# A change to a kernel

A Trainium2 kernel in raw Bass. Each change is traced through the code before it is run; then its result is given, and at the end why.

## The inputs

The reference program's inputs, by name, type and shape:

~~~text
x: float32 [12500, 32]
src: int32 [412500]
dst: int32 [412500]
edge_type_86: int32 [412500]
L0_gnn_attn_w: float32 [64]
L1_gnn_weight: float32 [16, 32, 32]
L1_gnn_w_comp: float32 [86, 16]
L1_gnn_self_loop_weight: float32 [32, 32]
L1_gnn_A1_w: float32 [32, 32]
L1_gnn_A1_b: float32 [32]
L1_gnn_A2_w: float32 [32, 32]
L1_gnn_A2_b: float32 [32]
L1_gnn_rel_emb: float32 [86, 32]
~~~

## The kernel

This version passes the check below. Parts that the changes do not touch are left out, as marked.

~~~python
from contextlib import ExitStack
import concourse.bass as bass
from concourse import mybir
fp32 = mybir.dt.float32
bf16 = mybir.dt.bfloat16
u32 = mybir.dt.uint32
ALU = mybir.AluOpType
ACT = mybir.ActivationFunctionType
AX = mybir.AxisListType
P = 128
N, D, E = 12500, 32, 412500
RELS, BASES = 86, 16
J = 98
NP = P * J
K = 62
GROUPS = 52
T = K * GROUPS
EP = P * T
EB = 512
NEB = EP // EB
SB = 14
SH = SB // 2
PAIRS = GROUPS // 2
F0 = D + 2
W0 = D + 3
RP = RELS // 2
HD = D // 2
W1 = D + 1 + HD
CN = 2 * D + RELS
JC = 2 * GROUPS
CHUNKS = 7
TB = 3
JQ = J // CHUNKS
WC = RELS * D + CN
PB = 512 // D
BIG = 1.0e38
FAR = 4.0e6
SLOPE = 0.01
EPS = 1e-5
assert E <= EP and T * (P - 1) < E and N <= NP and EP % EB == 0 and J % SB == 0
class Order:
    def __init__(self, engine, sem):
        self.engine, self.sem, self.base, self.count, self.per = engine, sem, 0, 0, None
    def done(self, ins):
        ins.then_inc(self.sem, 1)
        self.count += 1
        self.engine.wait_ge(self.sem, self.base + self.count)
    def enter(self, iteration, per):
        self.start, self.per = self.count, per
        self.base, self.count = self.start + iteration * per, 0
    def leave(self, iterations):
        assert self.count == self.per, (self.count, self.per)
        self.base, self.count = 0, self.start + iterations * self.per
def build(nc, x, src, dst, etype, attn_w, weight, w_comp, self_w, a1_w, a1_b, a2_w, a2_b, rel_emb, out):
    def dram(name, shape, dt=fp32):
        return nc.dram_tensor(name, shape, dt, kind="Internal").ap()
    src_d = dram("src_padded", (EP, 1), u32)
    row_d = dram("row_of_edge", (EP, 1), u32)
# ... lines 59 to 61 left out
    end_d = dram("end_of_node", (1 + NP,))
    feat0_d = dram("layer0_rows", (NP, F0))
    sdst_d = dram("dst_scores", (NP, 1))
    z0_d = dram("dst_score_at_starts", (EP, 1))
# ... lines 66 to 71 left out
    with ExitStack() as ctx:
        def sb(name, shape, dt=fp32):
            return ctx.enter_context(nc.sbuf_tensor(name, shape, dt))
        def sem(name):
            return ctx.enter_context(nc.semaphore(name))
        cont = sb("same_dst_as_before", [P, T])
        sdst_e = sb("dst_score_of_edge", [P, JC * D])
        curr = sdst_e[:, :].rearrange("p (j c) -> p j c", c=D)
        xt = sb("x_nodes", [P, J, D])
        h = sb("h_nodes", [P, J, D])
        agg = sb("aggregate_nodes", [P, J, W0])
        yhat = agg[:, :, :].rearrange("p j c -> p (j c)")[:, 0:J * D].rearrange("p (j c) -> p j c", c=D)
        zeros = sb("zeros", [P, K * D // 2])
        wall = sb("weights", [D + 1, WC])
        wlow = sb("weights_low", [D + 1, WC], bf16)
        wa = sb("weights_a", [P, WC], bf16)
        wb = sb("weights_b", [P, WC], bf16)
# ... lines 89 to 99 left out
        nid = sb("node_id", [P, J])
# ... lines 101 to 103 left out
        end = sb("end", [P, J])
# ... lines 105 to 108 left out
        scat = sb("start_index", [P, J], u32)
        last = sb("last_edge_index", [P, J], u32)
        srclast = sb("src_of_last_edge", [P, J], u32)
        idx = sb("edge_row_index", [P, 2, K], u32)
        one = sb("chunk_scalars", [P, 16])
        first_u = sb("first_dst_index", [P, 1], u32)
        cedge_u = sb("first_segment_end_index", [P, 1], u32)
        cbase_u = sb("chunk_base_u", [P, 1], u32)
# ... lines 117 to 120 left out
        cin = sb("carry_in", [P, 3, D + 1])
        cfix = sb("carry_fixed", [P, W0])
        cnb = sb("carry_back", [P, 2, D + 1])
        AW = 25800
        arena = sb("arena", [P, AW])
        def view(at, shape, dt=None):
            n = 1
            for s in shape:
                n *= s
            assert at + n <= AW
            v = arena[:, at:at + n]
            if dt is not None:
                v = v.bitcast(dt)
                shape = shape[:-1] + [shape[-1] * (2 if dt == bf16 else 1)]
            if len(shape) == 2:
                v = v.rearrange("p (a b) -> p a b", b=shape[1])
            if len(shape) == 3:
                v = v.rearrange("p (a b c) -> p a b c", b=shape[1], c=shape[2])
            return v
        place_at = [0]
        def take(shape, dt=None):
            v = view(place_at[0], shape, dt)
            n = 1
            for size in shape:
                n *= size
            place_at[0] += n
            return v
        srci, eti, dsti, dstf = (view(i * T, [T], dt) for i, dt in enumerate((u32, u32, u32, None)))
        samples = view(4 * T, [NEB])
        junk = sdst_e[:, 0:T]
        blocks = view(4 * T + NEB, [SB, EB])
        par = view(4 * T + NEB, [T, 2])
        rowi = eti
        z0 = view(0, [T])
        place_at[0] = 0
        g0 = view(4 * T + NEB + SB * EB, [2, K, F0])
        r0 = take([2, K, W0])
        b0 = take([K, D + 1])
        e0 = take([K])
        el0 = take([K])
# ... lines 161 to 164 left out
        x0 = take([2 * K])
# ... lines 166 to 190 left out
        cT = take([2, P])
        ct1 = take([2 * P])
        cn1 = take([P])
        ps = ctx.enter_context(nc.psum_tensor("ps", [P, 8, 512], fp32))
        s_in = sem("s_in")
        s_x = sem("s_x")
        s_w = sem("s_w")
        s_pool_init = sem("s_pool_init")
        s_set = sem("s_set")
        s_v = sem("s_v")
# ... lines 201 to 207 left out
        s_kblk = sem("s_kblk")
        s_blk = [sem(f"s_blk{i}") for i in range(2)]
        s_blk_used = sem("s_blk_used")
        s_end = sem("s_end")
        s_end_d = sem("s_end_d")
        s_start = sem("s_start")
# ... lines 214 to 216 left out
        s_sq = sem("s_sq")
        s_sdst = sem("s_sdst")
        s_sdst_d = sem("s_sdst_d")
        s_feat0 = sem("s_feat0")
        s_feat0_d = sem("s_feat0_d")
        s_zero_d = sem("s_zero_d")
        s_zero1_d = sem("s_zero1_d")
        s_z0_d = sem("s_z0_d")
        s_z0 = sem("s_z0")
        s_y0init = sem("s_y0init")
        s_idx0 = [sem(f"s_idx0_{i}") for i in range(2)]
        s_g0 = [sem(f"s_g0_{i}") for i in range(2)]
        s_g0_free = sem("s_g0_free")
        s_d0 = sem("s_d0")
        s_x0 = sem("s_x0")
        s_r0 = sem("s_r0")
        s_r0_d = [sem(f"s_r0_d{i}") for i in range(2)]
        s_r0_free = sem("s_r0_free")
        s_cin = sem("s_cin")
        s_ct = sem("s_ct")
# ... lines 237 to 246 left out
        s_wparts = sem("s_wparts")
# ... lines 248 to 254 left out
        s_wrel = sem("s_wrel")
# ... lines 256 to 284 left out
        SEG = -(-J // CHUNKS // TB) * TB
        SEGS = [SEG] * (CHUNKS - 1) + [J - SEG * (CHUNKS - 1)]
# ... lines 287 to 290 left out
        def edges(ap, lo, hi):
            return ap[lo * T:hi * T].rearrange("(p t) -> p t", t=T)
        def nodes(ap, lo, hi):
            return ap[lo * J:hi * J, :].rearrange("(p j) c -> p j c", j=J)
        def spread(ap, shape):
            return ap.unsqueeze(len(ap.shape)).to_broadcast(shape)
        block = ctx.enter_context(nc.Block())
        @block.sync
        def _(sp):
# ... lines 300 to 312 left out
            src_c = src_d.rearrange("(p t) c -> p (t c)", t=T)
            sp.dma_start(src_c, srci).then_inc(s_src_d, 16)
            sp.wait_ge(s_src_d, 16)
            for b in range(2):
                sp.dma_start(idx[:, b, :], src_c[:, b * K:(b + 1) * K]).then_inc(s_idx0[b], 16)
            sp.wait_ge(s_feat0, 1)
            sp.dma_start(feat0_d.rearrange("(p j) c -> p j c", j=J), agg[:, :, 0:F0]).then_inc(s_feat0_d, 16)
            sp.wait_ge(s_sdst, 1)
            sp.dma_start(sdst_d.rearrange("(p j) c -> p (j c)", j=J), small[:, :]).then_inc(s_sdst_d, 16)
            sp.wait_ge(s_dstf, 1)
# ... lines 323 to 330 left out
            sp.wait_ge(s_last_d, 16)
            sp.dma_start(samples, last_d.partition_broadcast(P)).then_inc(s_samples, 16)
            sp.wait_ge(s_set, 2)
            sp.dma_start(basis.rearrange("b (i o) -> b i o", o=D), weight).then_inc(s_w, 16)
            sp.dma_start(comp_t[:, :], w_comp.rearrange("r b -> b r"), allow_slow_non_contiguous=True)\
                .then_inc(s_w, 16)
            sp.dma_start(rel_t[:, :], rel_emb.rearrange("r a -> a r"), allow_slow_non_contiguous=True) \
                .then_inc(s_w, 16)
            sp.dma_start(a1b[:, 0:D], a1_w).then_inc(s_w, 16)
            sp.dma_start(a1b[:, D:D + 1], a1_b.rearrange("(a b) -> a b", b=1)).then_inc(s_w, 16)
            sp.dma_start(wself[:, :], self_w).then_inc(s_w, 16)
            for i, (w, bias) in enumerate(((a1_w, a1_b), (a2_w, a2_b))):
                at = RELS * D + i * D
                sp.dma_start(wall[0:D, at:at + D], w.rearrange("o i -> i o"), allow_slow_non_contiguous=True) \
                    .then_inc(s_w, 16)
                sp.dma_start(wall[D:D + 1, at:at + D], bias.rearrange("(a b) -> a b", a=1)).then_inc(s_w, 16)
            quarter = T // 4
            for i in range(4):
                sp.dma_start(z0_d.rearrange("(p t) c -> p (t c)", t=T)[:, i * quarter:(i + 1) * quarter],
                             zeros[:, 0:quarter]).then_inc(s_zero_d, 16)
            sp.wait_ge(s_row, 1)
            sp.dma_start(row_d.rearrange("(p t) c -> p (t c)", t=T), rowi).then_inc(s_index_d, 16)
            sp.dma_start(odd_d.rearrange("(p t) c -> p t c", t=T), par).then_inc(s_index_d, 16)
            sp.dma_start(end_d[0:1].rearrange("(a b) -> a b", a=1), zeros[0:1, 0:1]).then_inc(s_end_d, 16)
            sp.wait_ge(s_wparts, 1)
            high, middle, low = wa, wb, wlow
            for i, part in enumerate((high, middle, low)):
                sp.dma_start(wbias[i:i + 1, :], part[D:D + 1, RELS * D:WC]).then_inc(s_wplaced, 16)
            sp.wait_ge(s_wplaced, 48)
            for to, parts in ((wa, (middle, low, high)), (wb, (low, high, middle))):
                for i, part in enumerate(parts):
                    sp.dma_start(to[(i + 1) * D:(i + 2) * D, :], part[0:D, :]).then_inc(s_wplaced, 16)
            sp.wait_ge(s_end, 1)
            sp.dma_start(end_d[1:1 + NP].rearrange("(p j) -> p j", j=J), end[:, :]).then_inc(s_end_d, 16)
            sp.wait_ge(s_end_d, 32)
            sp.dma_start(start[:, :], end_d[0:NP].rearrange("(p j) -> p j", j=J)).then_inc(s_start, 16)
            row_c = row_d.rearrange("(p t) c -> p (t c)", t=T)
            sp.wait_ge(s_z0_d, 16 * J)
            sp.dma_start(z0, z0_d.rearrange("(p t) c -> p (t c)", t=T)).then_inc(s_z0, 16)
            z1_h = z1_d.rearrange("(p k t) c -> p k (t c)", p=P, t=K // 2)
            r0_c = r0_d.rearrange("(p t) c -> p t c", t=T)
            def store0(b, g, turn):
                sp.wait_ge(s_r0, g + 1)
                sp.dma_start(r0_c[:, bass.ds(g * K, K), :], r0[:, b, :, :]).then_inc(s_r0_d[b], 16)
                sp.wait_ge(s_r0_d[b], 16 * turn)
                sp.sem_inc(s_r0_free, 1)
                sp.dma_start(z1_h[:, bass.ds(g * 2, 2), :], zeros[:, :].unsqueeze(1).to_broadcast([P, 2, K * D // 2])) \
                    .then_inc(s_zero1_d, 16)
            with sp.Fori(0, PAIRS - 1) as it:
                for b in range(2):
                    store0(b, 2 * it + b, it + 1)
                    sp.dma_start(idx[:, b, :], src_c[:, bass.ds((2 * it + b + 2) * K, K)]).then_inc(s_idx0[b], 16)
            for b in range(2):
                store0(b, GROUPS - 2 + b, PAIRS)
            for b in range(2):
                sp.wait_ge(s_g0[b], 16 * K * PAIRS)
                sp.dma_start(idx[:, b, :], row_c[:, b * K:(b + 1) * K]).then_inc(s_idx1[b], 16)
            t_j = table_d.rearrange("(p j r) c -> p j (r c)", j=J, r=RP)
            def store_table(b, n):
                sp.wait_ge(s_ev_act, 6 * n + 12)
                sp.wait_ge(s_ev_dve, 4 * n + 8)
                sp.dma_start(t_j[:, bass.ds(n, 1), :].rearrange("p a c -> p (a c)"),
                             tb[:, b, :, :].rearrange("p r c -> p (r c)")).then_inc(s_tb[b], 16)
# ... lines 394 to 408 left out
            def load1(b, at):
                sp.dma_start(z1[:, b, :, :], z1_c[:, bass.ds(at, K), :]).then_inc(s_z1[b], 16)
            def load_odd(b, at):
                sp.dma_start(odd[:, b, :], odd_c[:, bass.ds(at * 2, 2 * K)]).then_inc(s_odd[b], 16)
            def store1(b, g, turn):
                sp.wait_ge(s_r1, g + 1)
                sp.dma_start(r1_c[:, bass.ds(g * K, K), :], r1[:, b, :, :]).then_inc(s_r1_d[b], 16)
                sp.wait_ge(s_r1_d[b], 16 * turn)
                sp.sem_inc(s_r1_free, 1)
# ... lines 418 to 420 left out
            with sp.Fori(0, PAIRS - 1) as it:
                for b in range(2):
                    sp.wait_ge(s_g1[b], 16 * K * (it + 1))
                    sp.dma_start(idx[:, b, :], row_c[:, bass.ds((2 * it + b + 2) * K, K)]).then_inc(s_idx1[b], 16)
                    sp.wait_ge(s_lg, 2 * it + b + 1)
                    load1(b, (2 * it + b + 2) * K)
# ... lines 427 to 443 left out
            sp.wait_ge(s_out_d, stores * 16)
            sp.wait_ge(s_zero1_d, 16 * GROUPS)
            sp.wait_ge(s_feat0_d, 16)
            sp.wait_ge(s_sdst_d, 16)
            sp.wait_ge(s_h1_d, 16)
# ... lines 449 to 451 left out
        def _(pool):
            def gather(tile, table, index, done):
                pool.indirect_dma_start(tile, None, table, bass.IndirectOffsetOnAxis(ap=index, axis=0)) \
                    .then_inc(done, 16)
# ... lines 456 to 459 left out
            pool.affine_select(out=ident[:, :], in_=ident[:, :], compare_op=ALU.not_equal, fill=1.0,
                               base=0, pattern=[[-1, P]], channel_multiplier=1).then_inc(s_pool_init, 1)
            pool.wait_ge(s_feat0_d, 16)
            for b in range(2):
                pool.wait_ge(s_idx0[b], 16)
                for k in range(K):
                    gather(g0[:, b, k, :], feat0_d, idx[:, b, k:k + 1], s_g0[b])
            pool.wait_ge(s_kblk, 1)
            pool.wait_ge(s_dst_d, 16)
            pool.wait_ge(s_index_d, 32)
            dst_b = dst_d.rearrange("(k e) c -> k (e c)", e=EB)
            for j in range(J):
                if j % SH == 0 and j >= SB:
                    pool.wait_ge(s_blk_used, j // SH - 1)
                gather(blocks[:, j % SB, :], dst_b, kblk[:, j:j + 1], s_blk[j // SH % 2])
            pool.wait_ge(s_nodeidx, 1)
            pool.wait_ge(s_zero_d, 64)
            pool.wait_ge(s_sdst_d, 16)
            gather(y0init, sdst_d, first_u[:, 0:1], s_y0init)
            for j in range(J):
                pool.indirect_dma_start(z0_d, bass.IndirectOffsetOnAxis(ap=scat[:, j:j + 1], axis=0),
                                        small[:, j:j + 1], None, bounds_check=EP - 1, oob_is_err=False) \
                    .then_inc(s_z0_d, 16)
            with pool.Fori(1, PAIRS) as it:
                for b in range(2):
                    pool.wait_ge(s_idx0[b], 16 * (it + 1))
                    pool.wait_ge(s_g0_free, 2 * it + b - 1)
                    pool.nop(nofuse=True)
                    for k in range(K):
                        gather(g0[:, b, k, :], feat0_d, idx[:, b, k:k + 1], s_g0[b])
            def fix(rows, width, all_stored, turn):
                pool.wait_ge(all_stored, GROUPS + 2)
                gather(crow[:, 0:width], rows, cedge_u[:, 0:1], s_crow)
                pool.wait_ge(s_cfix, turn)
                pool.indirect_dma_start(rows, bass.IndirectOffsetOnAxis(ap=cedge_u[:, 0:1], axis=0),
                                        cfix[:, 0:width], None).then_inc(s_cfix_d, 16)
                pool.wait_ge(s_cfix_d, 16 * turn)
            fix(r0_d, W0, s_r0_free, 1)
            for j in range(J):
                gather(agg[:, j, :], r0_d, last[:, j:j + 1], s_agg0[j // JQ])
            pool.wait_ge(s_zero1_d, 16 * GROUPS)
            for j in range(J):
                if j == SEG * (CHUNKS - 2):
# ... lines 503 to 522 left out
        @block.scalar
        def _(act):
            act.wait_ge(s_sqrt_in, 1)
            act.activation(curr[:, 0:J, :], agg[:, :, 0:D], ACT.Square).then_inc(s_sq, 1)
            act.wait_ge(s_sqrt_in, 2)
            act.activation(rstd[:, :], small[:, :], ACT.Sqrt).then_inc(s_sqrt, 1)
            act.wait_ge(s_pool_init, 4)
# ... lines 530 to 532 left out
            for q in range(0, D, per):
                n = min(per, D - q)
                act.activation(wall[0:D, 0:RELS * D].rearrange("i (r o) -> i o r", o=D)[:, q:q + n, :],
                               ps[0:D, q // per, 0:n * RELS].rearrange("i (o r) -> i o r", r=RELS),
                               ACT.Copy).then_inc(s_wrel, 1)
            act.activation(wall[:, RELS * D + 2 * D:WC], ps[0:D + 1, 7, 0:RELS], ACT.Copy).then_inc(s_wrel, 1)
            with act.Fori(0, GROUPS) as g:
                act.wait_ge(s_d0, g + 1)
                act.activation(x0, d0, ACT.Exp).then_inc(s_x0, 1)
            act.wait_ge(s_cd, 1)
            act.activation(cd[0:D + 1, :], cd[0:D + 1, :], ACT.Exp).then_inc(s_cx, 1)
            act.wait_ge(s_ce, 1)
            act.activation(one[:, 9:11], one[:, 9:11], ACT.Exp).then_inc(s_cex, 1)
            def root(c):
                at = slice(c * JQ, (c + 1) * JQ)
                act.wait_ge(s_sqrt_in, 3 + c)
                act.activation(rstd[:, at], small[:, at], ACT.Sqrt).then_inc(s_sqrt, 1)
# ... lines 550 to 552 left out
            def take_transposed(b):
                act.activation(hT[:, b, :], ps[:, 7, 0:2 * P], ACT.Copy).then_inc(s_hT, 1)
            act.wait_ge(s_tp, 1)
            take_transposed(0)
            def slot(n, b):
# ... lines 558 to 566 left out
                act.wait_ge(s_pnode, n + 2)
                act.activation(xs[:, b, :], ps[:, 6, 0:D], ACT.Copy).then_inc(s_ev_act, 1)
                act.activation(tb[:, b, :, D], ps[:, 6, 2 * D:CN], ACT.Copy).then_inc(s_ev_act, 1)
                act.activation(yhat[:, bass.ds(n, 1), :].rearrange("p a c -> p (a c)"), ps[:, 6, D:2 * D],
                               ACT.Copy).then_inc(s_ev_act, 1)
# ... lines 572 to 596 left out
        @block.tensor
        def _(pe):
            pe.wait_ge(s_w, 160)
            bas = basis.rearrange("b (i o) -> b i o", o=D)
            for q in range(D):
                nc.tensor.matmul(ps[0:D, q // 5, q % 5 * RELS:(q % 5 + 1) * RELS], bas[:, :, q], comp_t[:, :],
                                 start=True, stop=True)
            nc.tensor.matmul(ps[0:D + 1, 7, 0:RELS], a1b[:, :], rel_t[:, :], start=True, stop=True) \
                .then_inc(s_wps, 1)
            pe.wait_ge(s_pool_init, 4)
            pe.wait_ge(s_wrel, 8)
            pe.wait_ge(s_cin, 1)
            for i in range(3):
                ins = nc.tensor.transpose(ps[0:D + 1, 0, i * P:(i + 1) * P], cin[:, i, :], ident[:, :])
            ins.then_inc(s_ct, 1)
            pe.wait_ge(s_cback, 1)
            nc.tensor.transpose(ps[:, 1, 0:D + 1], cn[0:D + 1, :], ident[0:D + 1, 0:D + 1])
            nc.tensor.transpose(ps[:, 1, D + 1:2 * D + 2], cy[0:D + 1, :], ident[0:D + 1, 0:D + 1]) \
                .then_inc(s_cb, 1)
            pe.wait_ge(s_h1, 1)
            pe.wait_ge(s_identb, 1)
            pe.wait_ge(s_wplaced, 9 * 16)
            def transpose_slot(n):
                parts = hsp[:, bass.ds(n, 1), :].rearrange("p a c -> p (a c)")
                for i in range(2):
                    ins = nc.tensor.matmul(ps[:, 7, i * P:(i + 1) * P], parts[:, i * P:(i + 1) * P], identb[:, :],
                                           start=True, stop=True)
                ins.then_inc(s_tp, 1)
            transpose_slot(0)
            pe.nop(nofuse=True).then_inc(s_pnode, 1)
            def slot(n, b):
                pe.wait_ge(s_hT, n + 1)
                pe.nop(nofuse=True)
                transpose_slot(n + 1)
                for q in range(6):
                    if q % 2 == 0:
                        pe.wait_ge(s_ev_act, 6 * n + q // 2 + 1)
                    else:
                        pe.wait_ge(s_ev_dve, 4 * n + q // 2 + 1)
                    cols = min(PB, RELS - q * PB) * D
                    at = slice(q * 512, q * 512 + cols)
                    nc.tensor.matmul(ps[:, q, 0:cols], hT[:, b, 0:P], wa[:, at], start=True, stop=False)
                    nc.tensor.matmul(ps[:, q, 0:cols], hT[:, b, P:2 * P], wb[:, at], start=False, stop=True) \
                        .then_inc(s_pbank, 1)
                pe.wait_ge(s_ev_act, 6 * n + 6)
                at = slice(RELS * D, WC)
                nc.tensor.matmul(ps[:, 6, 0:CN], hT[:, b, 0:P], wa[:, at], start=True, stop=False)
# ... lines 644 to 646 left out
            for c in range(CHUNKS):
                pe.wait_ge(s_h1, min(c + 2, CHUNKS))
                with pe.Fori(0, SEGS[c] // TB) as it:
                    for u in range(TB):
# ... lines 651 to 653 left out
            with pe.Fori(0, GROUPS) as g:
                pe.wait_ge(s_cs, 2 * g + 2)
                for i in range(2):
                    ins = nc.tensor.transpose(ps[0:D, 4, i * P:(i + 1) * P], cs[:, i, :], ident[:, :])
                ins.then_inc(s_ctp, 1)
                pe.wait_ge(s_cT, g + 1)
                for i in range(2):
                    ins = nc.tensor.matmul(ps[:, 5, i * D:(i + 1) * D], cT[0:D, i, :], wself[:, :],
                                           start=True, stop=True)
                ins.then_inc(s_cmm, 1)
            pe.wait_ge(s_cin, 2)
            for i in range(2):
                ins = nc.tensor.transpose(ps[0:D, 0, i * P:(i + 1) * P], cin[:, i, 0:D], ident[:, :])
            ins.then_inc(s_ct, 1)
            pe.wait_ge(s_cback, 2)
            nc.tensor.transpose(ps[:, 1, 0:D], cn1[0:D, :], ident[0:D, 0:D]).then_inc(s_cb, 1)
        @block.vector
        def _(v):
# ... lines 672 to 677 left out
            v.memset(prev, -1.0)
            v.memset(dsti[:, pad:T], NP - 1).then_inc(s_set, 1)
            v.memset(zeros[:, :], 0.0)
            v.memset(ones3[:, :], 1.0)
            v.memset(wall[D:D + 1, 0:RELS * D], 0.0).then_inc(s_set, 1)
            v.memset(agg[:, :, D:D + 1], 1.0)
            v.wait_ge(s_pool_init, 2)
            v.tensor_copy(nid[:, :], nid_u[:, :])
            done(v.tensor_copy(cbase, cbase_u[:, :]))
            roots = [0]
            def layer_norm(at, count, xc, sq, to, square=None):
                sm, wide = small[:, at], [P, count, D]
                done(v.tensor_reduce(sm, xt[:, at, :], AX.X, ALU.add))
                done(v.tensor_scalar(sm, sm, -1.0 / D, None, ALU.mult))
                if square is None:
                    done(v.tensor_tensor(xc, xt[:, at, :], spread(sm, wide), ALU.add))
                    done(v.tensor_tensor(sq, xc, xc, ALU.mult))
                else:
                    v.tensor_tensor(xc, xt[:, at, :], spread(sm, wide), ALU.add).then_inc(s_sqrt_in, 1)
                    v.wait_ge(square, 1)
                done(v.tensor_reduce(sm, sq, AX.X, ALU.add))
                v.tensor_scalar(sm, sm, 1.0 / D, EPS, ALU.mult, ALU.add).then_inc(s_sqrt_in, 1)
                roots[0] += 1
                v.wait_ge(s_sqrt, roots[0])
                done(v.reciprocal(sm, rstd[:, at]))
                return v.scalar_tensor_tensor(out=to, in0=xc, scalar=0.0, in1=spread(sm, wide), op0=ALU.max,
                                              op1=ALU.mult)
            v.wait_ge(s_x, 5 * 16)
            sq0, h0 = curr[:, 0:J, :], agg[:, :, 0:D]
            done(layer_norm(slice(0, J), J, h0, sq0, h0, s_sq))
            def weighted(half):
                w = wattn[:, half * D:(half + 1) * D].unsqueeze(1).to_broadcast([P, J, D])
                done(v.tensor_tensor(sq0, h0, w, ALU.mult))
            weighted(0)
            v.tensor_reduce(agg[:, :, D + 1], sq0, AX.X, ALU.add).then_inc(s_feat0, 1)
            v.wait_ge(s_feat0, 1)
            weighted(1)
            v.tensor_reduce(small[:, :], sq0, AX.X, ALU.add).then_inc(s_sdst, 1)
            v.wait_ge(s_sdst, 1)
            v.wait_ge(s_in, 12 * 16)
            v.tensor_copy(dstf, dsti).then_inc(s_dstf, 1)
            v.wait_ge(s_dstf, 1)
            v.wait_ge(s_src_d, 16)
# ... lines 721 to 724 left out
            v.tensor_scalar(par[:, :, 0], par[:, :, 1], -1.0, 1.0, ALU.mult, ALU.add).then_inc(s_row, 1)
            v.wait_ge(s_samples, 16)
            for j in range(J):
                done(v.tensor_scalar(junk[:, 0:NEB], samples, nid[:, j:j + 1], None, ALU.is_le, ALU.add,
                                     accum_out=kcnt[:, j:j + 1]))
            done(v.tensor_scalar(kcnt[:, :], kcnt[:, :], float(NEB - 1), None, ALU.min))
            v.tensor_copy(kblk[:, :], kcnt[:, :]).then_inc(s_kblk, 1)
            v.tensor_copy(first_u[:, :], dsti[:, 0:1])
            v.tensor_tensor(cont[:, 1:T], dstf[:, 1:T], dstf[:, 0:T - 1], ALU.is_equal)
            done(v.tensor_scalar(junk, dstf, dstf[:, 0:1], None, ALU.is_equal, ALU.add, accum_out=cnt))
            v.wait_ge(s_prev, 16)
            done(v.tensor_tensor(cont[:, 0:1], dstf[:, 0:1], prev, ALU.is_equal))
            v.tensor_scalar(full, cnt, float(T), None, ALU.is_equal)
            done(v.tensor_tensor(cedge, cbase, cnt, ALU.add))
            v.tensor_tensor(thr, full, cont[:, 0:1], ALU.mult)
            done(v.tensor_scalar(cedge_u[:, :], cedge, -1.0, None, ALU.add))
            v.wait_ge(s_w, 160)
            v.wait_ge(s_wrel, 8)
            rest = junk[0:D + 1, 0:WC]
            done(v.tensor_copy(wa[0:D + 1, :], wall[:, :]))
            done(v.tensor_tensor(rest, wall[:, :], wa[0:D + 1, :], ALU.subtract))
            done(v.tensor_copy(wb[0:D + 1, :], rest))
            done(v.tensor_tensor(rest, rest, wb[0:D + 1, :], ALU.subtract))
            v.tensor_copy(wlow[:, :], rest).then_inc(s_wparts, 1)
            v.wait_ge(s_wparts, 1)
            for q in range(J // SH):
                v.wait_ge(s_blk[q % 2], 16 * SH * (q // 2 + 1))
                for i in range(SH):
# ... lines 753 to 759 left out
            v.scalar_tensor_tensor(out=end[:, :], in0=kcnt[:, :], scalar=float(EB), in1=ccnt[:, :], op0=ALU.mult,
                                   op1=ALU.add).then_inc(s_end, 1)
            v.wait_ge(s_start, 16)
            done(v.tensor_tensor(nonempty[:, :], start[:, :], end[:, :], ALU.is_lt))
            done(v.tensor_scalar(kcnt[:, :], nonempty[:, :], -FAR, FAR, ALU.mult, ALU.add))
            v.tensor_tensor(scat[:, :], start[:, :], kcnt[:, :], ALU.add)
            v.tensor_scalar(last[:, :], end[:, :], -1.0, 0.0, ALU.add, ALU.max).then_inc(s_nodeidx, 1)
            v.wait_ge(s_z0, 16)
            v.wait_ge(s_y0init, 16)
            v.wait_ge(s_nodeidx, 1)
            done(v.tensor_tensor_scan(sdst_e[:, 0:T], cont[:, :], z0, y0init, ALU.mult, ALU.add))
            v.memset(m0[:, 1, K:K + 1], -BIG).then_inc(s_g0_free, 2)
            v.memset(r0[:, 1, K - 1:K, :], 0.0).then_inc(s_r0_free, 2)
            v.wait_ge(s_r0_free, 2)
            with v.Fori(0, PAIRS) as it:
                order.enter(it, 10)
                for b in range(2):
                    g = 2 * it + b
                    at = bass.ds(g * K, K)
                    v.wait_ge(s_g0[b], 16 * K * (it + 1))
                    v.tensor_scalar(neg0, cont[:, at], BIG, -BIG, ALU.mult, ALU.add)
                    done(v.tensor_tensor(e0, g0[:, b, :, D + 1], sdst_e[:, at], ALU.add))
                    done(v.scalar_tensor_tensor(out=el0, in0=e0, scalar=SLOPE, in1=e0, op0=ALU.mult, op1=ALU.max))
                    v.tensor_copy(m0[:, b, 0:1], m0[:, 1 - b, K:K + 1])
                    done(v.tensor_tensor_scan(m0[:, b, 1:K + 1], neg0, el0, m0[:, 1 - b, K:K + 1], ALU.add, ALU.max))
                    v.tensor_tensor(d0[:, K:2 * K], el0, m0[:, b, 1:K + 1], ALU.subtract)
                    done(v.tensor_tensor(tm0, m0[:, b, 0:K], neg0, ALU.add))
                    v.tensor_tensor(d0[:, 0:K], tm0, m0[:, b, 1:K + 1], ALU.subtract).then_inc(s_d0, 1)
                    v.wait_ge(s_x0, g + 1)
                    v.tensor_tensor(b0, g0[:, b, :, 0:D + 1], spread(x0[:, K:2 * K], [P, K, D + 1]), ALU.mult) \
                        .then_inc(s_g0_free, 1)
                    v.wait_ge(s_g0_free, g + 3)
                    v.wait_ge(s_r0_free, g + 1)
                    v.tensor_copy(r0[:, b, :, D + 2], idx[:, b, :])
                    done(v.tensor_copy(r0[:, b, :, D + 1], m0[:, b, 1:K + 1]))
                    for c in range(D + 1):
                        ins = v.tensor_tensor_scan(r0[:, b, :, c], x0[:, 0:K], b0[:, :, c],
                                                   r0[:, 1 - b, K - 1, c:c + 1], ALU.mult, ALU.add)
                    ins.then_inc(s_r0, 1)
                    v.wait_ge(s_r0, g + 1)
                order.leave(PAIRS)
            F, C = D + 1, P - 1
            tail = r0[:, 1, K - 1, :]
            v.tensor_copy(cin[:, 0, :], tail[:, 0:F])
# ... lines 804 to 814 left out
            v.tensor_tensor(cd[0:F, 0:C], cf[0:F, 0:C], cy[0:F, 1:P], ALU.subtract)
            v.tensor_tensor(cd[0:F, P:P + C], maxs, cy[0:F, 1:P], ALU.subtract).then_inc(s_cd, 1)
            v.wait_ge(s_cx, 1)
            done(v.tensor_tensor(cf[0:F, 0:C], sums, cd[0:F, P:P + C], ALU.mult))
# ... lines 819 to 825 left out
            v.tensor_tensor(e1, crow[:, F:F + 1], mnew, ALU.subtract)
            v.tensor_tensor(e2, mcar, mnew, ALU.subtract).then_inc(s_ce, 1)
            v.wait_ge(s_cex, 1)
            done(v.tensor_scalar(crow[:, 0:F], crow[:, 0:F], e1, None, ALU.mult))
# ... lines 830 to 834 left out
            v.memset(hsp[:, J, :], 0.0)
            v.wait_ge(s_zero1_d, 16 * GROUPS)
            def finish(q):
                at, wide = slice(q * JQ, (q + 1) * JQ), [P, JQ, D]
# ... lines 839 to 846 left out
                def place(first, count, part):
                    return v.tensor_copy(blocks8[:, :, first:first + count, :],
                                         part.unsqueeze(2).to_broadcast([P, JQ, count, D]))
# ... lines 850 to 859 left out
            def slot(n, b):
                v.wait_ge(s_tb_free, n + 1)
                for q in (1, 3, 5):
                    rels = min(PB, RELS - q * PB)
                    v.wait_ge(s_pbank, 6 * n + q + 1)
                    v.tensor_copy(tb[:, b, q * PB:q * PB + rels, 0:D],
                                  ps[:, q, 0:rels * D].rearrange("p (r c) -> p r c", c=D)).then_inc(s_ev_dve, 1)
                v.wait_ge(s_ev_act, 6 * n + 10)
                v.tensor_copy(tb[:, b, :, D + 1:W1].rearrange("p (r a) c -> p r a c", a=2),
                              xs[:, b, :].rearrange("p (a c) -> p a c", a=2).unsqueeze(1)
                              .to_broadcast([P, RP, 2, HD])).then_inc(s_ev_dve, 1)
# ... lines 871 to 883 left out
            with v.Fori(0, PAIRS) as it:
                order.enter(it, 10)
                for b in range(2):
# ... lines 887 to 899 left out
                    done(v.tensor_tensor(pr[:, :, :, 0:HD], rows[:, :, :, D + 1:W1],
                                         z1[:, b, :, :].rearrange("p k (a c) -> p k a c", a=2), ALU.mult))
                    v.tensor_reduce(lg, pr.rearrange("p k a c -> p k (a c)"), AX.X, ALU.add).then_inc(s_lg, 1)
                    v.wait_ge(s_th, g + 1)
                    done(v.tensor_scalar(av, th, 0.0, None, ALU.max))
# ... lines 905 to 926 left out
            v.scalar_tensor_tensor(out=cfix[:, 0:D], in0=cnb[:, 0, 0:D], scalar=cont[:, 0:1], in1=crow[:, 0:D],
                                   op0=ALU.mult, op1=ALU.add).then_inc(s_cfix, 1)
            v.wait_ge(s_curr, GROUPS)
            for q in range(J // JQ):
                at = slice(q * JQ, (q + 1) * JQ)
# ... lines 932 to 936 left out
INPUTS = ["x", "src", "dst", "edge_type_86", "L0_gnn_attn_w", "L1_gnn_weight", "L1_gnn_w_comp",
          "L1_gnn_self_loop_weight", "L1_gnn_A1_w", "L1_gnn_A1_b", "L1_gnn_A2_w", "L1_gnn_A2_b", "L1_gnn_rel_emb"]
def kernel(**inputs):
# ... lines 940 to 944 left out
    for name in INPUTS:
        a = np.ascontiguousarray(inputs[name])
        arrays[f"in_{name}"] = a
        args.append(nc.dram_tensor(f"in_{name}", a.shape, mybir.dt.from_np(a.dtype), kind="ExternalInput").ap())
    args.append(nc.dram_tensor("out_0", (N, D), fp32, kind="ExternalOutput").ap())
# ... lines 950 to 953 left out
~~~

## The check

Each version is built for the chip and then run in the instruction-level simulator with its race detector on. The run must end, and the outputs must be finite and agree with the reference within bounds. A version can fail by a data race, a semaphore race, a deadlock, NaN or inf, wrong values, a read of memory that it has not written, or a refusal by the build. The simulator fills memory that was never written with NaN and refuses most reads of bytes that still belong to an earlier tile.

## Change 1, to the kernel above

~~~diff
--- before.py
+++ after.py
@@ -21,6 +21,8 @@
 SB = 14
 SH = SB // 2
 PAIRS = GROUPS // 2
+NB = 4
+QUADS = GROUPS // NB
 F0 = D + 2
 W0 = D + 3
 RP = RELS // 2
@@ -109,7 +111,7 @@
         scat = sb("start_index", [P, J], u32)
         last = sb("last_edge_index", [P, J], u32)
         srclast = sb("src_of_last_edge", [P, J], u32)
-        idx = sb("edge_row_index", [P, 2, K], u32)
+        idx = sb("edge_row_index", [P, NB, K], u32)
         one = sb("chunk_scalars", [P, 16])
         first_u = sb("first_dst_index", [P, 1], u32)
         cedge_u = sb("first_segment_end_index", [P, 1], u32)
@@ -121,6 +123,7 @@
         cin = sb("carry_in", [P, 3, D + 1])
         cfix = sb("carry_fixed", [P, W0])
         cnb = sb("carry_back", [P, 2, D + 1])
+        ps = ctx.enter_context(nc.psum_tensor("ps", [P, 8, 512], fp32))
         AW = 25800
         arena = sb("arena", [P, AW])
         def view(at, shape, dt=None):
@@ -148,12 +151,15 @@
         srci, eti, dsti, dstf = (view(i * T, [T], dt) for i, dt in enumerate((u32, u32, u32, None)))
         samples = view(4 * T, [NEB])
         junk = sdst_e[:, 0:T]
-        blocks = view(4 * T + NEB, [SB, EB])
+        blocks = view(0, [SB, EB])
         par = view(4 * T + NEB, [T, 2])
         rowi = eti
         z0 = view(0, [T])
         place_at[0] = 0
-        g0 = view(4 * T + NEB + SB * EB, [2, K, F0])
+        g0_from_top = view(AW - NB * K * F0, [NB, K, F0])
+        g0 = [g0_from_top[:, NB - 1 - b, :, :] for b in range(NB)]
+        feat0 = agg[:, :, :].rearrange("p j c -> p (j c)")[:, 0:J * F0].rearrange("p (j c) -> p j c", c=F0)
+        counted = ps[:, 6:8, :].rearrange("p b c -> p (b c)")[:, 0:NEB]
         r0 = take([2, K, W0])
         b0 = take([K, D + 1])
         e0 = take([K])
@@ -191,7 +197,6 @@
         cT = take([2, P])
         ct1 = take([2 * P])
         cn1 = take([P])
-        ps = ctx.enter_context(nc.psum_tensor("ps", [P, 8, 512], fp32))
         s_in = sem("s_in")
         s_x = sem("s_x")
         s_w = sem("s_w")
@@ -224,13 +229,13 @@
         s_z0_d = sem("s_z0_d")
         s_z0 = sem("s_z0")
         s_y0init = sem("s_y0init")
-        s_idx0 = [sem(f"s_idx0_{i}") for i in range(2)]
-        s_g0 = [sem(f"s_g0_{i}") for i in range(2)]
+        s_idx0 = [sem(f"s_idx0_{i}") for i in range(NB)]
+        s_g0 = [sem(f"s_g0_{i}") for i in range(NB)]
         s_g0_free = sem("s_g0_free")
         s_d0 = sem("s_d0")
         s_x0 = sem("s_x0")
         s_r0 = sem("s_r0")
-        s_r0_d = [sem(f"s_r0_d{i}") for i in range(2)]
+        s_r0_d = [sem(f"s_r0_d{i}") for i in range(NB)]
         s_r0_free = sem("s_r0_free")
         s_cin = sem("s_cin")
         s_ct = sem("s_ct")
@@ -313,10 +318,10 @@
             src_c = src_d.rearrange("(p t) c -> p (t c)", t=T)
             sp.dma_start(src_c, srci).then_inc(s_src_d, 16)
             sp.wait_ge(s_src_d, 16)
-            for b in range(2):
+            for b in range(NB):
                 sp.dma_start(idx[:, b, :], src_c[:, b * K:(b + 1) * K]).then_inc(s_idx0[b], 16)
             sp.wait_ge(s_feat0, 1)
-            sp.dma_start(feat0_d.rearrange("(p j) c -> p j c", j=J), agg[:, :, 0:F0]).then_inc(s_feat0_d, 16)
+            sp.dma_start(feat0_d.rearrange("(p j) c -> p j c", j=J), feat0).then_inc(s_feat0_d, 16)
             sp.wait_ge(s_sdst, 1)
             sp.dma_start(sdst_d.rearrange("(p j) c -> p (j c)", j=J), small[:, :]).then_inc(s_sdst_d, 16)
             sp.wait_ge(s_dstf, 1)
@@ -352,6 +357,13 @@
             sp.dma_start(row_d.rearrange("(p t) c -> p (t c)", t=T), rowi).then_inc(s_index_d, 16)
             sp.dma_start(odd_d.rearrange("(p t) c -> p t c", t=T), par).then_inc(s_index_d, 16)
             sp.dma_start(end_d[0:1].rearrange("(a b) -> a b", a=1), zeros[0:1, 0:1]).then_inc(s_end_d, 16)
+            sp.wait_ge(s_end, 1)
+            sp.dma_start(end_d[1:1 + NP].rearrange("(p j) -> p j", j=J), end[:, :]).then_inc(s_end_d, 16)
+            sp.wait_ge(s_end_d, 32)
+            sp.dma_start(start[:, :], end_d[0:NP].rearrange("(p j) -> p j", j=J)).then_inc(s_start, 16)
+            row_c = row_d.rearrange("(p t) c -> p (t c)", t=T)
+            sp.wait_ge(s_z0_d, 16 * J)
+            sp.dma_start(z0, z0_d.rearrange("(p t) c -> p (t c)", t=T)).then_inc(s_z0, 16)
             sp.wait_ge(s_wparts, 1)
             high, middle, low = wa, wb, wlow
             for i, part in enumerate((high, middle, low)):
@@ -360,30 +372,23 @@
             for to, parts in ((wa, (middle, low, high)), (wb, (low, high, middle))):
                 for i, part in enumerate(parts):
                     sp.dma_start(to[(i + 1) * D:(i + 2) * D, :], part[0:D, :]).then_inc(s_wplaced, 16)
-            sp.wait_ge(s_end, 1)
-            sp.dma_start(end_d[1:1 + NP].rearrange("(p j) -> p j", j=J), end[:, :]).then_inc(s_end_d, 16)
-            sp.wait_ge(s_end_d, 32)
-            sp.dma_start(start[:, :], end_d[0:NP].rearrange("(p j) -> p j", j=J)).then_inc(s_start, 16)
-            row_c = row_d.rearrange("(p t) c -> p (t c)", t=T)
-            sp.wait_ge(s_z0_d, 16 * J)
-            sp.dma_start(z0, z0_d.rearrange("(p t) c -> p (t c)", t=T)).then_inc(s_z0, 16)
             z1_h = z1_d.rearrange("(p k t) c -> p k (t c)", p=P, t=K // 2)
             r0_c = r0_d.rearrange("(p t) c -> p t c", t=T)
             def store0(b, g, turn):
                 sp.wait_ge(s_r0, g + 1)
-                sp.dma_start(r0_c[:, bass.ds(g * K, K), :], r0[:, b, :, :]).then_inc(s_r0_d[b], 16)
+                sp.dma_start(r0_c[:, bass.ds(g * K, K), :], r0[:, b % 2, :, :]).then_inc(s_r0_d[b], 16)
                 sp.wait_ge(s_r0_d[b], 16 * turn)
                 sp.sem_inc(s_r0_free, 1)
                 sp.dma_start(z1_h[:, bass.ds(g * 2, 2), :], zeros[:, :].unsqueeze(1).to_broadcast([P, 2, K * D // 2])) \
                     .then_inc(s_zero1_d, 16)
-            with sp.Fori(0, PAIRS - 1) as it:
-                for b in range(2):
-                    store0(b, 2 * it + b, it + 1)
-                    sp.dma_start(idx[:, b, :], src_c[:, bass.ds((2 * it + b + 2) * K, K)]).then_inc(s_idx0[b], 16)
+            with sp.Fori(0, QUADS - 1) as it:
+                for b in range(NB):
+                    store0(b, NB * it + b, it + 1)
+                    sp.dma_start(idx[:, b, :], src_c[:, bass.ds((NB * it + b + NB) * K, K)]).then_inc(s_idx0[b], 16)
+            for b in range(NB):
+                store0(b, GROUPS - NB + b, QUADS)
             for b in range(2):
-                store0(b, GROUPS - 2 + b, PAIRS)
-            for b in range(2):
-                sp.wait_ge(s_g0[b], 16 * K * PAIRS)
+                sp.wait_ge(s_g0[b], 16 * K * QUADS)
                 sp.dma_start(idx[:, b, :], row_c[:, b * K:(b + 1) * K]).then_inc(s_idx1[b], 16)
             t_j = table_d.rearrange("(p j r) c -> p j (r c)", j=J, r=RP)
             def store_table(b, n):
@@ -460,10 +465,12 @@
             pool.affine_select(out=ident[:, :], in_=ident[:, :], compare_op=ALU.not_equal, fill=1.0,
                                base=0, pattern=[[-1, P]], channel_multiplier=1).then_inc(s_pool_init, 1)
             pool.wait_ge(s_feat0_d, 16)
-            for b in range(2):
+            def first0(b):
                 pool.wait_ge(s_idx0[b], 16)
                 for k in range(K):
-                    gather(g0[:, b, k, :], feat0_d, idx[:, b, k:k + 1], s_g0[b])
+                    gather(g0[b][:, k, :], feat0_d, idx[:, b, k:k + 1], s_g0[b])
+            first0(0)
+            first0(1)
             pool.wait_ge(s_kblk, 1)
             pool.wait_ge(s_dst_d, 16)
             pool.wait_ge(s_index_d, 32)
@@ -472,6 +479,7 @@
                 if j % SH == 0 and j >= SB:
                     pool.wait_ge(s_blk_used, j // SH - 1)
                 gather(blocks[:, j % SB, :], dst_b, kblk[:, j:j + 1], s_blk[j // SH % 2])
+            first0(2)
             pool.wait_ge(s_nodeidx, 1)
             pool.wait_ge(s_zero_d, 64)
             pool.wait_ge(s_sdst_d, 16)
@@ -480,13 +488,14 @@
                 pool.indirect_dma_start(z0_d, bass.IndirectOffsetOnAxis(ap=scat[:, j:j + 1], axis=0),
                                         small[:, j:j + 1], None, bounds_check=EP - 1, oob_is_err=False) \
                     .then_inc(s_z0_d, 16)
-            with pool.Fori(1, PAIRS) as it:
-                for b in range(2):
+            first0(3)
+            with pool.Fori(1, QUADS) as it:
+                for b in range(NB):
                     pool.wait_ge(s_idx0[b], 16 * (it + 1))
-                    pool.wait_ge(s_g0_free, 2 * it + b - 1)
+                    pool.wait_ge(s_g0_free, NB * it + b - 1)
                     pool.nop(nofuse=True)
                     for k in range(K):
-                        gather(g0[:, b, k, :], feat0_d, idx[:, b, k:k + 1], s_g0[b])
+                        gather(g0[b][:, k, :], feat0_d, idx[:, b, k:k + 1], s_g0[b])
             def fix(rows, width, all_stored, turn):
                 pool.wait_ge(all_stored, GROUPS + 2)
                 gather(crow[:, 0:width], rows, cedge_u[:, 0:1], s_crow)
@@ -523,7 +532,7 @@
         @block.scalar
         def _(act):
             act.wait_ge(s_sqrt_in, 1)
-            act.activation(curr[:, 0:J, :], agg[:, :, 0:D], ACT.Square).then_inc(s_sq, 1)
+            act.activation(curr[:, 0:J, :], feat0[:, :, 0:D], ACT.Square).then_inc(s_sq, 1)
             act.wait_ge(s_sqrt_in, 2)
             act.activation(rstd[:, :], small[:, :], ACT.Sqrt).then_inc(s_sqrt, 1)
             act.wait_ge(s_pool_init, 4)
@@ -597,6 +606,7 @@
         @block.tensor
         def _(pe):
             pe.wait_ge(s_w, 160)
+            pe.wait_ge(s_kblk, 1)
             bas = basis.rearrange("b (i o) -> b i o", o=D)
             for q in range(D):
                 nc.tensor.matmul(ps[0:D, q // 5, q % 5 * RELS:(q % 5 + 1) * RELS], bas[:, :, q], comp_t[:, :],
@@ -680,7 +690,7 @@
             v.memset(zeros[:, :], 0.0)
             v.memset(ones3[:, :], 1.0)
             v.memset(wall[D:D + 1, 0:RELS * D], 0.0).then_inc(s_set, 1)
-            v.memset(agg[:, :, D:D + 1], 1.0)
+            v.memset(feat0[:, :, D:D + 1], 1.0)
             v.wait_ge(s_pool_init, 2)
             v.tensor_copy(nid[:, :], nid_u[:, :])
             done(v.tensor_copy(cbase, cbase_u[:, :]))
@@ -703,13 +713,13 @@
                 return v.scalar_tensor_tensor(out=to, in0=xc, scalar=0.0, in1=spread(sm, wide), op0=ALU.max,
                                               op1=ALU.mult)
             v.wait_ge(s_x, 5 * 16)
-            sq0, h0 = curr[:, 0:J, :], agg[:, :, 0:D]
+            sq0, h0 = curr[:, 0:J, :], feat0[:, :, 0:D]
             done(layer_norm(slice(0, J), J, h0, sq0, h0, s_sq))
             def weighted(half):
                 w = wattn[:, half * D:(half + 1) * D].unsqueeze(1).to_broadcast([P, J, D])
                 done(v.tensor_tensor(sq0, h0, w, ALU.mult))
             weighted(0)
-            v.tensor_reduce(agg[:, :, D + 1], sq0, AX.X, ALU.add).then_inc(s_feat0, 1)
+            v.tensor_reduce(feat0[:, :, D + 1], sq0, AX.X, ALU.add).then_inc(s_feat0, 1)
             v.wait_ge(s_feat0, 1)
             weighted(1)
             v.tensor_reduce(small[:, :], sq0, AX.X, ALU.add).then_inc(s_sdst, 1)
@@ -725,11 +735,11 @@
             v.tensor_scalar(par[:, :, 0], par[:, :, 1], -1.0, 1.0, ALU.mult, ALU.add).then_inc(s_row, 1)
             v.wait_ge(s_samples, 16)
             for j in range(J):
-                done(v.tensor_scalar(junk[:, 0:NEB], samples, nid[:, j:j + 1], None, ALU.is_le, ALU.add,
+                done(v.tensor_scalar(counted, samples, nid[:, j:j + 1], None, ALU.is_le, ALU.add,
                                      accum_out=kcnt[:, j:j + 1]))
+            v.tensor_copy(first_u[:, :], dsti[:, 0:1])
             done(v.tensor_scalar(kcnt[:, :], kcnt[:, :], float(NEB - 1), None, ALU.min))
             v.tensor_copy(kblk[:, :], kcnt[:, :]).then_inc(s_kblk, 1)
-            v.tensor_copy(first_u[:, :], dsti[:, 0:1])
             v.tensor_tensor(cont[:, 1:T], dstf[:, 1:T], dstf[:, 0:T - 1], ALU.is_equal)
             done(v.tensor_scalar(junk, dstf, dstf[:, 0:1], None, ALU.is_equal, ALU.add, accum_out=cnt))
             v.wait_ge(s_prev, 16)
@@ -738,15 +748,6 @@
             done(v.tensor_tensor(cedge, cbase, cnt, ALU.add))
             v.tensor_tensor(thr, full, cont[:, 0:1], ALU.mult)
             done(v.tensor_scalar(cedge_u[:, :], cedge, -1.0, None, ALU.add))
-            v.wait_ge(s_w, 160)
-            v.wait_ge(s_wrel, 8)
-            rest = junk[0:D + 1, 0:WC]
-            done(v.tensor_copy(wa[0:D + 1, :], wall[:, :]))
-            done(v.tensor_tensor(rest, wall[:, :], wa[0:D + 1, :], ALU.subtract))
-            done(v.tensor_copy(wb[0:D + 1, :], rest))
-            done(v.tensor_tensor(rest, rest, wb[0:D + 1, :], ALU.subtract))
-            v.tensor_copy(wlow[:, :], rest).then_inc(s_wparts, 1)
-            v.wait_ge(s_wparts, 1)
             for q in range(J // SH):
                 v.wait_ge(s_blk[q % 2], 16 * SH * (q // 2 + 1))
                 for i in range(SH):
@@ -764,6 +765,15 @@
             done(v.tensor_scalar(kcnt[:, :], nonempty[:, :], -FAR, FAR, ALU.mult, ALU.add))
             v.tensor_tensor(scat[:, :], start[:, :], kcnt[:, :], ALU.add)
             v.tensor_scalar(last[:, :], end[:, :], -1.0, 0.0, ALU.add, ALU.max).then_inc(s_nodeidx, 1)
+            v.wait_ge(s_w, 160)
+            v.wait_ge(s_wrel, 8)
+            rest = junk[0:D + 1, 0:WC]
+            done(v.tensor_copy(wa[0:D + 1, :], wall[:, :]))
+            done(v.tensor_tensor(rest, wall[:, :], wa[0:D + 1, :], ALU.subtract))
+            done(v.tensor_copy(wb[0:D + 1, :], rest))
+            done(v.tensor_tensor(rest, rest, wb[0:D + 1, :], ALU.subtract))
+            v.tensor_copy(wlow[:, :], rest).then_inc(s_wparts, 1)
+            v.wait_ge(s_wparts, 1)
             v.wait_ge(s_z0, 16)
             v.wait_ge(s_y0init, 16)
             v.wait_ge(s_nodeidx, 1)
@@ -771,14 +781,14 @@
             v.memset(m0[:, 1, K:K + 1], -BIG).then_inc(s_g0_free, 2)
             v.memset(r0[:, 1, K - 1:K, :], 0.0).then_inc(s_r0_free, 2)
             v.wait_ge(s_r0_free, 2)
-            with v.Fori(0, PAIRS) as it:
-                order.enter(it, 10)
-                for b in range(2):
-                    g = 2 * it + b
+            with v.Fori(0, QUADS) as it:
+                order.enter(it, 5 * NB)
+                for u in range(NB):
+                    g, b = NB * it + u, u % 2
                     at = bass.ds(g * K, K)
-                    v.wait_ge(s_g0[b], 16 * K * (it + 1))
+                    v.wait_ge(s_g0[u], 16 * K * (it + 1))
                     v.tensor_scalar(neg0, cont[:, at], BIG, -BIG, ALU.mult, ALU.add)
-                    done(v.tensor_tensor(e0, g0[:, b, :, D + 1], sdst_e[:, at], ALU.add))
+                    done(v.tensor_tensor(e0, g0[u][:, :, D + 1], sdst_e[:, at], ALU.add))
                     done(v.scalar_tensor_tensor(out=el0, in0=e0, scalar=SLOPE, in1=e0, op0=ALU.mult, op1=ALU.max))
                     v.tensor_copy(m0[:, b, 0:1], m0[:, 1 - b, K:K + 1])
                     done(v.tensor_tensor_scan(m0[:, b, 1:K + 1], neg0, el0, m0[:, 1 - b, K:K + 1], ALU.add, ALU.max))
@@ -786,18 +796,18 @@
                     done(v.tensor_tensor(tm0, m0[:, b, 0:K], neg0, ALU.add))
                     v.tensor_tensor(d0[:, 0:K], tm0, m0[:, b, 1:K + 1], ALU.subtract).then_inc(s_d0, 1)
                     v.wait_ge(s_x0, g + 1)
-                    v.tensor_tensor(b0, g0[:, b, :, 0:D + 1], spread(x0[:, K:2 * K], [P, K, D + 1]), ALU.mult) \
+                    v.tensor_tensor(b0, g0[u][:, :, 0:D + 1], spread(x0[:, K:2 * K], [P, K, D + 1]), ALU.mult) \
                         .then_inc(s_g0_free, 1)
                     v.wait_ge(s_g0_free, g + 3)
                     v.wait_ge(s_r0_free, g + 1)
-                    v.tensor_copy(r0[:, b, :, D + 2], idx[:, b, :])
+                    v.tensor_copy(r0[:, b, :, D + 2], idx[:, u, :])
                     done(v.tensor_copy(r0[:, b, :, D + 1], m0[:, b, 1:K + 1]))
                     for c in range(D + 1):
                         ins = v.tensor_tensor_scan(r0[:, b, :, c], x0[:, 0:K], b0[:, :, c],
                                                    r0[:, 1 - b, K - 1, c:c + 1], ALU.mult, ALU.add)
                     ins.then_inc(s_r0, 1)
                     v.wait_ge(s_r0, g + 1)
-                order.leave(PAIRS)
+                order.leave(QUADS)
             F, C = D + 1, P - 1
             tail = r0[:, 1, K - 1, :]
             v.tensor_copy(cin[:, 0, :], tail[:, 0:F])
~~~

### Trace

1. The diff by hunk.
- Constants `NB = 4`, `QUADS = 13`.
- `idx` grows from 2 to 4 slots, 496 bytes per partition.
- `ps` is allocated before the arena.
- `blocks` moves to arena word 0. `g0` becomes four slots from the arena top. `feat0` is a packed view of `agg`. `counted` is a view of PSUM banks 6 and 7.
- `s_idx0`, `s_g0` and `s_r0_d` become lists of 4.
- SP loads four `idx` slots, stores `feat0`, moves the end/start/z0 sequence before `s_wparts`, and runs the stores in fours.
- Pool uses `first0(0..3)` and `Fori(1, QUADS)`.
- ACT squares `feat0`. PE gains `pe.wait_ge(s_kblk, 1)`.
- DVE writes `counted`, copies `first_u` earlier, splits the weights after `s_nodeidx`, and runs layer 0 in 13 trips of four.

2. Arena words. T = 3224 and NEB = 128*3224/512 = 806.
- `srci` is 0-3224, `eti`/`rowi` 3224-6448, `dsti` 6448-9672, `dstf` 9672-12896, `samples` 12896-13702, `par` 13702-20150.
- `blocks` is now 0-7168, over `srci`, `rowi` and the first 720 words of `dsti`.
- `g0_from_top` starts at 25800-8432 = 17368. Slot 3 is 17368-19476, slot 2 19476-21584, slot 1 21584-23692, slot 0 23692-25800.

3. Can a block gather overwrite bytes still read? Pool waits for `s_kblk`, `s_dst_d` and `s_index_d` 32 first. The `srci` store is covered because DVE passed `v.wait_ge(s_src_d, 16)` before `s_kblk`. The `rowi` store is one of the two that raise `s_index_d`. The late reader of `dsti[:, 0:1]` was the `first_u` copy, formerly after `s_kblk`. It now precedes both the awaited clamp of `kcnt` and the `kblk` copy that raises the semaphore, and VectorE is strict FIFO. After that point the only arena words that `cont` and `cnt` read are those of `dstf`, which lies above 7168.

4. Does `par` collide with new gathers? Slots 0 and 1 start at 21584, past 20150, so their early gathers are clear of it. Slots 2 and 3 overlap `par`. Both are gathered after `pool.wait_ge(s_index_d, 32)`, which covers the `odd_d` store, and `par` was computed before `s_row`.

5. `z0` (0-3224) now lies over `blocks`. SP loads it after `s_z0_d` 16*98. Those scatters follow `s_nodeidx`, raised after DVE read every block. The scan reads `z0` after `s_z0`, and the `r0` memset follows that awaited scan.
The printed layer-0 takes are 4340 + 2046 + small arrays, near 7000 words, well below 17368. Lines 161 to 164 and 166 to 190 are unseen; of the takes printed, none is written in the top region before layer 0 ends.

6. `feat0`: 98*34 = 3332 words fit in 98*35 = 3430. Column D is set by the memset, columns 0 to D-1 by the layer norm, and D+1 by the reduce that raises `s_feat0`. ACT's Square reads `feat0` under the same view in which `xc` was written. The store reads this packed view, so rows of 34 reach `feat0_d` in the right order. Later gathers fill all 35 columns of each `agg` row, and Pool has passed `s_feat0_d` by then.

7. Is `counted` legal? It is fp32, so the 4-byte write rule for PSUM holds. The input `samples` is SBUF and the accumulator output `kcnt` is SBUF. The 806 columns fill bank 6 and 294 columns of bank 7. The Trainium skill limits a matmul output to one bank; it states no such limit for a VectorE write and says one instruction may read several banks. Who else touches these banks? PE writes bank 6 (q = 30, 31) and bank 7, but now waits for `s_kblk`, raised after the last awaited count. ACT's evacuations depend on those matmuls, although the exact wait is in lines 530 to 532. The full-array value is only scratch; successive writes to it are separated by `done`.

8. Does PE's wait close a cycle? `s_kblk` needs `s_samples`, `s_src_d` and the two early `s_sqrt_in` exchanges. None of the printed producers needs PE. The DVE wait on `s_wrel` has moved after `s_nodeidx`, so DVE no longer needs PE before the blocks.

9. SP order.
- SP waits for `s_end`, stores it, then loads `start`. DVE needs `s_start` for `s_nodeidx`.
- SP waits for `s_z0_d`. Pool needs `s_nodeidx`, `s_zero_d` and `s_sdst_d`, all available; `first0(2)` needs `s_idx0[2]`, loaded early.
- SP waits for `s_wparts`. DVE raises it before `v.wait_ge(s_z0, 16)`, needing only `s_w` and `s_wrel`.
Nothing in this chain returns to itself. PE's 144 on `s_wplaced` is still 3 + 6 transfers of 16.
The scratch `rest` is in `sdst_e`. `wlow` is written and awaited before the scan overwrites `sdst_e`, and the part DMAs read `wa`, `wb` and `wlow` only.

10. Layer-0 gathers. Group G = 4*it + b reuses the slot of G-4. The initial increment is 2, and releasing group G-4 brings `s_g0_free` to 2 + (G-3) = G-1, exactly `NB * it + b - 1`.
- G = 4: needs 3, group 0 released.
- G = 24: needs 23, group 20 released.
- G = 51: needs 50, group 47 released.
`s_idx0[b]` 16*(it+1) also holds it, since the reload follows `store0` of G-4. The last reload, it = 11, b = 3, is group 51. DVE's read of `idx[:, u, :]` precedes `s_r0`, so the reload cannot overtake it. The slot's old gathers were all awaited by `s_g0[u]`.

11. Does `r0` keep two slots safely? `b = u % 2` equals g's parity because 4*it is even. `s_r0_free` g+1 means stores 0 to g-2 are complete: g = 0 passes on 2, g = 2 needs store 0, g = 51 needs store 49. SP stores `r0[:, b % 2]` and waits for its own `s_r0_d[b]` at 16*turn, final 16*13. The tail is `r0[:, 1, K - 1]`, group 51. The total of 52 + 2 still serves `fix`.

12. Counts. Five `done` calls per group (e0, el0, scan, tm0, copy) give 20 = `5 * NB`, and 13*20 = 260 equals the former 26*10. `s_g0[b]` ends at 16*62*13 = 12896, the value SP awaits before refilling `idx` 0 and 1. By then every `store0` is done, so their DVE reads have ended. ACT's 52 trips match `s_d0` and `s_x0` per group.

13. Could PE's later start expose `basis`? Its definition is unseen. The writes DVE now does before `s_wrel` are the block results and index columns; the weight split and scan remain behind that wait. The visible lines show no overlap.

14. No fault was met. The riskiest new access is the block gather over `dsti`, closed by the `first_u` copy placed before the `s_kblk` increment. The two-bank VectorE write remains a smaller doubt, together with hidden lines. The forecast is that the build succeeds and the outputs agree.

Verdict before the run: it passes the check (chance of passing: 83 in 100).

### Result

The version passed the check. It also gave the right result on a Trainium2 chip.

## Why change 1 passed

A near version failed with a data race:

~~~text
RaceCondition: Single-core race (core 0)
WRITE(arena) without proper synchronization with prior op WRITE(arena) that updates s_g0_0 to 16, but this WRITE only waited on s_g0_0 >= 0. The prior op is SDMA packets on SWDGE queue 0 (qPoolDynamic) engines 0,1,2,3,4,5,6,7,8,9,10,11,12,13,14,15 (#0 on engine 0).
Prior Instruction I-484 :  PL DMACopy out=[dt.float32@arena_set+17368:[[25800, 128], [1, 34]]] in=[dt.float32@layer0_rows_set:[[34, 12544], [1, 34]], dt.uint32@edge_row_index_set:[[248, 128], [1, 1]], R[Pool_last_index_482]] queue=qPoolDynamic mode=Copy oob_is_err=True cce_op=AluOpType.bypass single_packet=False ant_dge_precooked=False  update:S[s_g0_0]+=16
[cut]
~~~

From that version to this one:

~~~diff
--- before.py
+++ after.py
@@ -157,5 +157,6 @@
         z0 = view(0, [T])
         place_at[0] = 0
-        g0 = view(AW - NB * K * F0, [NB, K, F0])
+        g0_from_top = view(AW - NB * K * F0, [NB, K, F0])
+        g0 = [g0_from_top[:, NB - 1 - b, :, :] for b in range(NB)]
         feat0 = agg[:, :, :].rearrange("p j c -> p (j c)")[:, 0:J * F0].rearrange("p (j c) -> p j c", c=F0)
         counted = ps[:, 6:8, :].rearrange("p b c -> p (b c)")[:, 0:NEB]
@@ -468,5 +469,5 @@
                 pool.wait_ge(s_idx0[b], 16)
                 for k in range(K):
-                    gather(g0[:, b, k, :], feat0_d, idx[:, b, k:k + 1], s_g0[b])
+                    gather(g0[b][:, k, :], feat0_d, idx[:, b, k:k + 1], s_g0[b])
             first0(0)
             first0(1)
@@ -495,5 +496,5 @@
                     pool.nop(nofuse=True)
                     for k in range(K):
-                        gather(g0[:, b, k, :], feat0_d, idx[:, b, k:k + 1], s_g0[b])
+                        gather(g0[b][:, k, :], feat0_d, idx[:, b, k:k + 1], s_g0[b])
             def fix(rows, width, all_stored, turn):
                 pool.wait_ge(all_stored, GROUPS + 2)
@@ -788,5 +789,5 @@
                     v.wait_ge(s_g0[u], 16 * K * (it + 1))
                     v.tensor_scalar(neg0, cont[:, at], BIG, -BIG, ALU.mult, ALU.add)
-                    done(v.tensor_tensor(e0, g0[:, u, :, D + 1], sdst_e[:, at], ALU.add))
+                    done(v.tensor_tensor(e0, g0[u][:, :, D + 1], sdst_e[:, at], ALU.add))
                     done(v.scalar_tensor_tensor(out=el0, in0=e0, scalar=SLOPE, in1=e0, op0=ALU.mult, op1=ALU.max))
                     v.tensor_copy(m0[:, b, 0:1], m0[:, 1 - b, K:K + 1])
@@ -796,5 +797,5 @@
                     v.tensor_tensor(d0[:, 0:K], tm0, m0[:, b, 1:K + 1], ALU.subtract).then_inc(s_d0, 1)
                     v.wait_ge(s_x0, g + 1)
-                    v.tensor_tensor(b0, g0[:, u, :, 0:D + 1], spread(x0[:, K:2 * K], [P, K, D + 1]), ALU.mult) \
+                    v.tensor_tensor(b0, g0[u][:, :, 0:D + 1], spread(x0[:, K:2 * K], [P, K, D + 1]), ALU.mult) \
                         .then_inc(s_g0_free, 1)
                     v.wait_ge(s_g0_free, g + 3)
~~~

The easiest place to break was the arena. `par` spans words 13702 to 20150, and the four gather slots span 17368 to 25800. `first0(0)` and `first0(1)` run after only `s_feat0_d` and `s_idx0[b]`, so nothing orders them with DVE's writes of `par`.

`g0 = [g0_from_top[:, NB - 1 - b, :, :] for b in range(NB)]` keeps this right. Slot 0 starts at 23692 and slot 1 at 21584, both above `par`. Slots 3 (17368) and 2 (19476) do overlap `par`, but they are gathered after `pool.wait_ge(s_index_d, 32)`, which covers the stores of `rowi` and `par`.

The near version put slot 0 at the bottom. Its message names that gather, I-484, at `arena_set+17368`, raising `s_g0_0`, against a later arena write that had waited only for `s_g0_0 >= 0`. The second instruction is cut off; it is likely a DVE write of `par`. By the same layout, slot 1 (19476 to 21584) would have overlapped it too.

The kernel before the change had `g0` at 20870, also above `par`. The deciding rule comes from the message and the code: a later write over bytes that a gather writes needs that gather known complete, as by a wait on its semaphore. The DMA page agrees that the completion semaphore is the ordering a kernel author has.

The trace in hindsight. The forecast was right. Step 4 decided it: slots 0 and 1 lie clear of `par`, while slots 2 and 3 wait for `s_index_d`. Step 14 ranked the block gather over `dsti` as riskier, yet the near version's run broke at step 4's place. 

The result settles, for the checker and the one chip run, step 7's doubt over a VectorE write across two PSUM banks and step 13's over `basis`. Step 5 (the unseen takes), step 7 (ACT's wait) and step 13 rested partly on left-out lines.

To carry over. When buffers in a hand-placed arena are moved or multiplied, compute each slot's word range and check that slots filled before a wait avoid every range that the wait protects. The order of slots within one region can decide this.
